# A change to a kernel

A Trainium2 kernel in Tile for eight cores. Each change is traced through the code before it is run; then its result is given, and at the end why.

## The inputs

From the reference program:

~~~python
kernel_name = 'mk_metaformer_d1_conv_nchw96_cbf418'
~~~

The reference program's inputs, by name, type and shape, before any split over the cores:

~~~text
x: bfloat16 [4, 96, 256, 256]
L0_conv_Wv: bfloat16 [96, 96]
L0_conv_bv: bfloat16 [96]
L0_conv_Wqk: bfloat16 [192, 96]
L0_conv_bqk: bfloat16 [192]
L0_conv_Wm1: bfloat16 [2, 256]
L0_conv_bm1: bfloat16 [256]
L0_conv_Wm2: bfloat16 [256, 3]
L0_conv_bm2: bfloat16 [3]
L0_conv_Wdw: bfloat16 [96, 1, 5, 5]
L0_conv_bdw: bfloat16 [96]
L0_conv_Wp: bfloat16 [96, 96]
L0_conv_bp: bfloat16 [96]
L0_ffn_W1: bfloat16 [384, 96]
L0_ffn_b1: bfloat16 [384]
L0_ffn_W2: bfloat16 [96, 384]
L0_ffn_b2: bfloat16 [96]
~~~

## The kernel

This version passes the check below.

~~~python
import numpy as np
import concourse.bass as bass
from concourse import mybir
from concourse.kernels.custom_comms.mesh import tile_mesh_allgather_device
from concourse.replica_groups import get_cc_xor_peer_info
BF = mybir.dt.bfloat16
F16 = mybir.dt.float16
F32 = mybir.dt.float32
I16 = mybir.dt.int16
I32 = mybir.dt.int32
ALU = mybir.AluOpType
ACT = mybir.ActivationFunctionType
AX = mybir.AxisListType
C = 96
HID = 384
NB = 16
T = 2048
SCALE = 32.0 ** -0.5
CHUNKS = [(s,) for s in range(16)]
EARLY = {"x", "sqa", "vc", "q", "k", "vt", "P", "am", "av", "ar", "rf", "rbf", "Rb"}
BOUNDS = (float(np.exp(38.0)), float(np.exp(30.0)), 40.0)
MAGIC = 1.5 * 2.0 ** 31
def input_shard_spec():
    return {"x": (("core_a", "core_b"), None, None, None)}
def _consts():
    ident = np.eye(128, dtype=np.float32)
    d = -(np.arange(15) - 7).astype(np.float32)
    v = np.sign(d) * np.log1p(np.abs(d))
    rel = np.stack([np.repeat(v, 15), np.tile(v, 15)]).astype(np.float32)
    p = np.arange(128)
    my, mx, w2 = (p % 64) // 8, p % 8, p // 64
    n = np.arange(64)
    ny, nx = n // 8, n % 8
    same_c = ((mx[:, None] < 4) == (nx[None] < 4)) | (w2[:, None] == 0)
    same_r = (my[:, None] < 4) == (ny[None] < 4)
    sel = np.zeros((128, 16, 32), np.float32)
    for j in range(16):
        sel[p, j, 2 * j + w2] = 1.0
    flags = np.zeros((2, 128), np.float32)
    flags[1] = 1.0
    return ident, rel, same_c.astype(np.float32), (~same_r).astype(np.float32), sel, flags
def kernel(tc, ins, outs):
    nc = tc.nc
    out = outs[0]
    x = ins["x"]
    hh = nc.sync.partition_id() % 2
    hh = nc.sync.snap(hh)
    ident_c, rel_c, samec_c, diffr_c, sel_c, flags_c = _consts()
    d_ident = nc.inline_tensor(ident_c, name="c_ident")
    d_rel = nc.inline_tensor(rel_c, name="c_rel")
    d_samec = nc.inline_tensor(samec_c, name="c_samec")
    d_diffr = nc.inline_tensor(diffr_c, name="c_diffr")
    d_sel = nc.inline_tensor(sel_c.reshape(128, 512), name="c_sel")
    d_flags = nc.inline_tensor(flags_c, name="c_flags")
    from contextlib import ExitStack
    es = ExitStack()
    with es:
        cp = es.enter_context(tc.tile_pool(name="consts", bufs=1))
        pp = es.enter_context(tc.tile_pool(name="psum", bufs=1, space=bass.MemoryType.PSUM))
        dp = es.enter_context(tc.tile_pool(name="dram", bufs=1, space=bass.MemoryType.DRAM))
        def W(shape, dt, tag, bufs=1):
            return (pools.get("guarded") or (wpb if tag in EARLY else pools["late"])).tile(shape, dt, name=tag, tag=tag, bufs=bufs)
        def PS(tag=None, bufs=None, shape=(128, 512), dt=F32):
            n = int(np.prod(shape[1:]))
            v = pp.tile([128, 512 if dt == F32 else 1024], dt, name="bank", tag="bank", bufs=8)[:shape[0], :n]
            if len(shape) == 3:
                v = v.rearrange("p (a b) -> p a b", b=shape[2])
            return v
        ident = cp.tile([128, 128], BF, name="ident")
        idf16 = cp.tile([128, 128], F16, name="idf16")
        sel = cp.tile([128, 16, 32], BF, name="sel")
        flag = cp.tile([128, 1], F32, name="flag")
        nflag = cp.tile([128, 1], F32, name="nflag")
        ones = cp.tile([128, 1], BF, name="ones")
        pools = {}
        es2 = es.enter_context(ExitStack())
        wpb = es2.enter_context(tc.tile_pool(name="early", bufs=1))
        def load_rows(dst, i0, n):
            xi = x[0]
            if i0 + n <= 126:
                nc.sync.dma_start(dst, xi[:, bass.ds(hh * 128 + (2 + i0), n), :])
            elif i0 >= 126:
                nc.sync.dma_start(dst, xi[:, bass.ds(hh * (-128) + (128 + i0 - 126), n), :])
            else:
                k = 126 - i0
                load_rows(dst[:, 0:k], i0, k)
                load_rows(dst[:, k:n], 126, n - k)
        first_x = {}
        for s_ in range(2):
            first_x[s_] = W([C, T], BF, "x", 3)
            load_rows(first_x[s_][:].rearrange("c (r w) -> c r w", w=256), 2 + 8 * s_, 8)
        stage_pool = tc.tile_pool(name="stage", bufs=1)
        sp = stage_pool.__enter__()
        idst = sp.tile([128, 128], F32, name="idst")
        nc.sync.dma_start(idst[:], d_ident[:, :])
        nc.vector.tensor_copy(ident[:], idst[:])
        nc.vector.tensor_copy(idf16[:], idst[:])
        nc.vector.memset(ones[:], 1.0)
        nc.sync.dma_start(flag[:], d_flags[bass.ds(hh, 1), :].rearrange("a p -> p a"))
        nc.vector.tensor_scalar(nflag[:], flag[:], -1.0, 1.0, op0=ALU.mult, op1=ALU.add)
        gacc = cp.tile([128, NB, 6], F32, name="gacc")
        gmax = cp.tile([C, 64], F32, name="gmax")
        gval = cp.tile([128, 3], F32, name="gval")
        glim = cp.tile([128, 3], F32, name="glim")
        gbit = cp.tile([128, 3], BF, name="gbit")
        gmine = cp.tile([1, 16], F32, name="gmine")
        gall = cp.tile([1, 8, 16], F32, name="gall")
        gsum = cp.tile([1, 1], F32, name="gsum")
        gint = cp.tile([1, 1], I32, name="gint")
        nc.gpsimd.memset(gmax[:], 0.0)
        nc.gpsimd.memset(gval[:], 0.0)
        nc.gpsimd.memset(gmine[:], 0.0)
        for i, b in enumerate(BOUNDS):
            nc.gpsimd.memset(glim[:, i:i + 1], b)
        relt = sp.tile([2, 225], F32, name="relt")
        nc.sync.dma_start(relt[:], d_rel[:, :])
        wm1r = sp.tile([2, 256], BF, name="wm1r")
        nc.sync.dma_start(wm1r[:], ins["L0_conv_Wm1"][:, :])
        wm1 = sp.tile([2, 256], F32, name="wm1")
        nc.vector.tensor_copy(wm1[:], wm1r[:])
        bm1r = sp.tile([128, 2], BF, name="bm1r")
        nc.sync.dma_start(bm1r[:], ins["L0_conv_bm1"][:].rearrange("(i p) -> p i", p=128))
        bm1 = sp.tile([128, 2], F32, name="bm1")
        nc.vector.tensor_copy(bm1[:], bm1r[:])
        wm2r = sp.tile([128, 2, 3], BF, name="wm2r")
        nc.sync.dma_start(wm2r[:], ins["L0_conv_Wm2"][:, :].rearrange("(i p) h -> p i h", p=128))
        wm2 = sp.tile([128, 2, 3], F16, name="wm2")
        nc.vector.tensor_copy(wm2[:], wm2r[:])
        bm2r = sp.tile([128, 3], BF, name="bm2r")
        nc.sync.dma_start(bm2r[:], ins["L0_conv_bm2"][:].partition_broadcast(128))
        hid = sp.tile([128, 2, 15, 15], F32, name="hid")
        for i in range(2):
            ps = PS(shape=(128, 225))
            nc.tensor.matmul(ps[:], wm1[:, i * 128:(i + 1) * 128], relt[:], start=True, stop=True)
            nc.scalar.activation(hid[:, i].rearrange("p a b -> p (a b)"), ps[:], ACT.Relu, bias=bm1[:, i:i + 1])
        mc = sp.tile([128, 64], F32, name="mc")
        mr_ = sp.tile([128, 64], F32, name="mr_")
        nc.sync.dma_start(mc[:], d_samec[:, :])
        nc.sync.dma_start(mr_[:], d_diffr[:, :])
        wT = {}
        for nm, key, bkey, r0 in (("q", "L0_conv_Wqk", "L0_conv_bqk", 0), ("k", "L0_conv_Wqk", "L0_conv_bqk", 96), ("v", "L0_conv_Wv", "L0_conv_bv", 0)):
            raw = sp.tile([C, C], BF, name="raw" + nm)
            nc.sync.dma_start(raw[:], ins[key][r0:r0 + C, :])
            s = sp.tile([C, 1], F32, name="rs" + nm)
            nc.vector.tensor_reduce(s[:], raw[:], AX.X, ALU.add)
            nc.vector.tensor_scalar(s[:], s[:], -1.0 / C, None, op0=ALU.mult)
            cen = sp.tile([C, C], F16, name="cen" + nm)
            nc.vector.tensor_scalar(cen[:], raw[:], s[:, 0:1], None, op0=ALU.add)
            ps = PS(shape=(C, C))
            nc.tensor.matmul(ps[:], cen[:], idf16[:C, :C], start=True, stop=True)
            w = cp.tile([128, C], F16, name="wT" + nm)
            nc.vector.memset(w[C:128, :], 0.0)
            nc.vector.tensor_copy(w[:C, :], ps[:])
            br = sp.tile([C + 1, C], BF, name="br" + nm)
            nc.sync.dma_start(br[C:C + 1, :], ins[bkey][r0:r0 + C].rearrange("(a o) -> a o", a=1))
            nc.vector.tensor_copy(w[C:C + 1, :], br[C:C + 1, :])
            wT[nm] = w
        rawp = sp.tile([C, C], BF, name="rawp")
        nc.sync.dma_start(rawp[:], ins["L0_conv_Wp"][:, :])
        ps = PS(shape=(C, C))
        nc.tensor.matmul(ps[:], rawp[:], ident[:C, :C], start=True, stop=True)
        wpT = cp.tile([128, C], BF, name="wpT")
        nc.vector.memset(wpT[C:128, :], 0.0)
        nc.vector.tensor_copy(wpT[:C, :], ps[:])
        bdw = sp.tile([C, 1], BF, name="bdw")
        nc.sync.dma_start(bdw[:], ins["L0_conv_bdw"][:].rearrange("(o a) -> o a", a=1))
        bpr = sp.tile([C, 1], BF, name="bpr")
        nc.sync.dma_start(bpr[:], ins["L0_conv_bp"][:].rearrange("(o a) -> o a", a=1))
        ps = PS(shape=(C, 1))
        nc.tensor.matmul(ps[:], wpT[:C, :], bdw[:], start=True, stop=True)
        cvec = cp.tile([C, 1], F32, name="cvec")
        nc.vector.tensor_tensor(cvec[:], ps[:], bpr[:], op=ALU.add)
        h8 = sp.tile([128, 2, 2, 8, 15, 8], F16, name="h8")
        for b0 in range(8):
            nc.vector.tensor_copy(h8[:, 0, :, b0], hid[:, :, :, b0:b0 + 8])
            nc.vector.tensor_tensor(h8[:, 1, :, b0], hid[:, :, :, b0:b0 + 8], h8[:, 0, :, b0], op=ALU.subtract)
        w1T = cp.tile([128, HID], F16, name="w1T")
        w2T = cp.tile([128, 3, C], F16, name="w2T")
        b1 = cp.tile([128, 3], F32, name="b1")
        b2 = cp.tile([C, 1], F32, name="b2")
        w1r = [sp.tile([128, C], BF, name="w1r%d" % i) for i in range(3)]
        for i in range(3):
            nc.sync.dma_start(w1r[i][:], ins["L0_ffn_W1"][i * 128:(i + 1) * 128, :])
        w2r = sp.tile([C, HID], BF, name="w2r")
        nc.sync.dma_start(w2r[:], ins["L0_ffn_W2"][:, :])
        b1r = sp.tile([128, 3], BF, name="b1r")
        nc.sync.dma_start(b1r[:], ins["L0_ffn_b1"][:].rearrange("(i p) -> p i", p=128))
        b2r = sp.tile([C, 1], BF, name="b2r")
        nc.sync.dma_start(b2r[:], ins["L0_ffn_b2"][:].rearrange("(p a) -> p a", a=1))
        def ffn_weights():
            def q_mul_tile(dst_f16, src):
                nc.vector.tensor_copy(dst_f16, src)
                nc.vector.tensor_scalar(dst_f16.bitcast(I16), dst_f16.bitcast(I16), MAGIC, MAGIC, op0=ALU.add, op1=ALU.subtract)
            nc.vector.memset(w1T[C:128, :], 0.0)
            for i in range(3):
                rq = sp.tile([128, C], F16, name="w1q%d" % i)
                q_mul_tile(rq[:], w1r[i][:])
                ps = PS(shape=(C, 128), dt=F16)
                nc.tensor.transpose(ps[:], rq[:], idf16[:])
                nc.vector.tensor_copy(w1T[:C, i * 128:(i + 1) * 128], ps[:])
            rq = sp.tile([C, HID], F16, name="w2q")
            q_mul_tile(rq[:], w2r[:])
            for i in range(3):
                ps = PS(shape=(128, C), dt=F16)
                nc.tensor.transpose(ps[:], rq[:, i * 128:(i + 1) * 128], idf16[:C, :C])
                nc.vector.tensor_copy(w2T[:, i, :], ps[:])
            b1h = sp.tile([128, 4], F16, name="b1h")
            nc.vector.tensor_copy(b1h[:, 0:3], b1r[:])
            nc.vector.tensor_copy(b1h[:C, 3:4], b2r[:])
            nc.vector.tensor_scalar(b1h[:, 0:3].bitcast(I16), b1h[:, 0:3].bitcast(I16), MAGIC, MAGIC, op0=ALU.add, op1=ALU.subtract)
            nc.vector.tensor_scalar(b1h[:C, 3:4].bitcast(I16), b1h[:C, 3:4].bitcast(I16), MAGIC, MAGIC, op0=ALU.add, op1=ALU.subtract)
            nc.vector.tensor_copy(b1[:], b1h[:, 0:3])
            nc.vector.tensor_copy(b2[:], b1h[:C, 3:4])
        EB = cp.tile([128, 4, 3, 64], BF, name="EB")
        bias_ps = []
        def bias_sums(n0, n1):
            if n0 == 0:
                bias_ps.append(PS(shape=(64, 64, 3)))
            psb = bias_ps[0]
            for n in range(n0, n1):
                ny, nx = n // 8, n % 8
                for i in range(4):
                    nc.tensor.matmul(psb[:, n, :], h8[:, i // 2, i % 2, 7 - nx, 7 - ny:15 - ny, :].rearrange("p a b -> p (a b)"), wm2[:, i % 2, :], start=(i == 0), stop=(i == 3))
        def bias_table():
            psb = bias_ps[0]
            bsum = sp.tile([128, 64, 3], F32, name="bsum")
            nc.vector.tensor_tensor(bsum[:64], psb[:], bm2r[:64].unsqueeze(1).to_broadcast([64, 64, 3]), op=ALU.add)
            psb = PS(shape=(128, 64, 3))
            nc.tensor.matmul(psb[64:128].rearrange("p n h -> p (n h)"), idst[:64, :64], bsum[:64].rearrange("p n h -> p (n h)"), start=True, stop=True)
            nc.vector.tensor_copy(bsum[64:128], psb[64:128])
            bh = sp.tile([128, 3, 64], F32, name="bh")
            bt3 = sp.tile([128, 3, 64], F32, name="bt3")
            lbs = [sp.tile([128, 3, 64], F32, name="lb%d" % i) for i in range(3)]
            rowf = sp.tile([128, 64], F32, name="rowf")
            nc.vector.tensor_scalar(rowf[:], mr_[:], flag[:, 0:1], None, op0=ALU.mult)
            nc.vector.tensor_scalar(rowf[:], rowf[:], -1.0, 1.0, op0=ALU.mult, op1=ALU.add)
            nc.vector.tensor_copy(bh[:], bsum[:].rearrange("p n h -> p h n"))
            b3 = [128, 3, 64]
            nc.vector.tensor_reduce(gval[:, 2:3], bh[:].rearrange("p h n -> p (h n)"), AX.X, ALU.max)
            nc.sync.dma_start(LBd[:, 0], bh[:])
            both = sp.tile([128, 64], F32, name="both")
            nc.vector.tensor_tensor(both[:], mc[:], rowf[:], op=ALU.mult)
            nc.scalar.activation(EB[:, 0].rearrange("p h n -> p (h n)"), bh[:].rearrange("p h n -> p (h n)"), ACT.Exp)
            for i, m_ in ((1, mc), (2, rowf), (3, both)):
                nc.vector.tensor_scalar(m_[:], m_[:], 100.0, -100.0, op0=ALU.mult, op1=ALU.add)
                bt3 = lbs[i - 1]
                nc.vector.tensor_tensor(bt3[:], bh[:], m_[:].unsqueeze(1).to_broadcast(b3), op=ALU.add)
                nc.sync.dma_start(LBd[:, i], bt3[:])
                nc.scalar.activation(EB[:, i].rearrange("p h n -> p (h n)"), bt3[:].rearrange("p h n -> p (h n)"), ACT.Exp)
        sels = sp.tile([128, 16, 32], F32, name="sels")
        nc.sync.dma_start(sels[:].rearrange("p a b -> p (a b)"), d_sel[:, :])
        nc.vector.tensor_copy(sel[:], sels[:])
        wdr = sp.tile([C, 5, 5], BF, name="wdr")
        nc.sync.dma_start(wdr[:].rearrange("c a b -> c (a b)"), ins["L0_conv_Wdw"][:, 0, :, :].rearrange("c a b -> c (a b)"))
        Z = [dp.tile([C, 3, 20, 2, 32], BF, name="Zd%d" % i) for i in range(2)]
        def put_z(i, w):
            wi = sp.tile([C, 3, 20, 2, 16, 2], BF, name="wi%d" % i)
            for t in range(3):
                for par in range(2):
                    for q in range(2):
                        nc.vector.tensor_copy(wi[:, t, :, par, :, q], w[:, 5 - 2 * t - par + q])
            nc.sync.dma_start(Z[i][:].rearrange("c t r p s -> c (t r p s)"), wi[:].rearrange("c t r p s q -> c (t r p s q)"))
        wz = sp.tile([C, 7, 20, 16], BF, name="wz")
        wf = wz[:].rearrange("c d r s -> c d (r s)")
        nc.vector.memset(wz[:], 0.0)
        for dx in range(5):
            for dy in range(5):
                d = 5 - dx
                o = 16 * dy
                nc.vector.tensor_copy(wf[:, d, o:o + 15 * 17 + 1:17], wdr[:, dy, dx:dx + 1].to_broadcast([C, 16]))
        put_z(0, wz)
        CW = cp.tile([128, 3, 32, 128], BF, name="CWt")
        def load_cw(zt, r0, r1, g0=0, g1=32):
            for c_ in range(3):
                for t in range(3):
                    src = zt[:, t, r0:r1].rearrange("(g c) r p s -> c (r p) g s", c=3)[c_]
                    nc.sync.dma_start(CW[c_ * 40 + 2 * r0:c_ * 40 + 2 * r1, t, g0:g1, c_ * 32:c_ * 32 + 32], src[:, g0:g1])
        def late_taps():
            wl = sp.tile([C, 7, 20, 16], BF, name="wl")
            nc.vector.tensor_copy(wl[:].rearrange("c d r s -> c (d r s)"), wz[:].rearrange("c d r s -> c (d r s)"))
            for (r, s) in ((14, 10), (14, 11), (15, 11), (12, 12), (13, 12), (13, 13)):
                nc.vector.tensor_scalar(wl[:, :, r, s], wl[:, :, r, s], nflag[:C, 0:1], None, op0=ALU.mult)
            wfl = sp.tile([C, 5, 5], F32, name="wfl")
            nc.vector.tensor_scalar(wfl[:], wdr[:], flag[:C, 0:1], None, op0=ALU.mult)
            for (r, s, dy) in ((12, 10, 4), (11, 11, 4), (12, 11, 3), (15, 12, 1), (16, 12, 0), (15, 13, 0)):
                for dx in range(5):
                    d = 5 - dx
                    nc.vector.tensor_tensor(wl[:, d, r, s:s + 1], wl[:, d, r, s:s + 1], wfl[:, dy, dx:dx + 1], op=ALU.add)
            put_z(1, wl)
            stage_pool.__exit__(None, None, None)
            pools["late"] = es2.enter_context(tc.tile_pool(name="late", bufs=1, reuse_waits="tile"))
        LBd = dp.tile([128, 4, 3, 64], F32, name="LBd")
        Vd = dp.tile([C, 132, 2, 130], BF, name="Vd")
        CVd = [dp.tile([C, 16, 2, 128], BF, name="CVd%d" % u) for u in range(8)]
        Rd = [dp.tile([C, 64], BF, name="Rd%d" % s) for s in range(16)]
        every = [nc.dram_tensor("every%d" % c, [8, C, len(bs) * T], BF) for c, bs in enumerate(CHUNKS)]
        mhalf = cp.tile([128, 16], F32, name="mhalf")
        nc.vector.memset(mhalf[:], -0.5)
        xs_t = [cp.tile([128, T], F16, name="xs%d" % i) for i in range(2)]
        ao_t = [cp.tile([128, 8, 256], BF, name="ao%d" % i) for i in range(5)]
        cv_t = [cp.tile([128, 8, 2, 128], BF, name="cv%d" % i) for i in range(2)]
        xe = sp.tile([128, 1024], F16, name="xe")
        tt_t = [cp.tile([128, T], F16, name="tt%d" % i) for i in range(2)]
        ts_t = [cp.tile([128, 128], F16, name="ts%d" % i) for i in range(2)]
        ta_t = [cp.tile([128, 128], F16, name="ta%d" % i) for i in range(2)]
        te = sp.tile([128, 128], F16, name="te")
        pick = cp.tile([128, 16, C], F16, name="pick")
        nc.vector.tensor_copy(pick[:], idf16[:, 0:16].unsqueeze(2).to_broadcast([128, 16, C]))
        for t_ in ts_t + ta_t + [te]:
            nc.gpsimd.memset(t_[:], 0.0)
        xc_t = [cp.tile([C, 512], F16, name="xc%d" % i) for i in range(2)]
        ci_t = cp.tile([128, 32, 130], BF, name="ci")
        for t_ in xs_t + [xe]:
            nc.gpsimd.memset(t_[C:128, :].bitcast(F32), 0.0)
            nc.gpsimd.memset(t_[C:C + 1, :], 1.0)
        def clear_pads(part):
            if part == 0:
                nc.gpsimd.memset(CW[:].rearrange("p a b c -> p (a b c)").bitcast(F32), 0.0)
                nc.gpsimd.memset(ci_t[96:128].rearrange("p a b -> p (a b)").bitcast(F32), 0.0)
            if part == 1:
                for t_ in ao_t:
                    nc.gpsimd.memset(t_[C:128].rearrange("p a b -> p (a b)").bitcast(F32), 0.0)
            if part == 2:
                for t_ in cv_t:
                    nc.gpsimd.memset(t_[C:128].rearrange("p a b c -> p (a b c)").bitcast(F32), 0.0)
                for t_ in tt_t:
                    nc.gpsimd.memset(t_[C:128, :].bitcast(F32), 0.0)
        cen = cp.tile([C, C], F16, name="cen")
        nc.vector.tensor_scalar(cen[:], idf16[:C, :C], 1.0 / C, None, op0=ALU.subtract)
        def evac(e, o, i):
            if e == "v":
                nc.vector.tensor_copy(o, i)
            else:
                nc.scalar.activation(o, i, ACT.Copy)
        class Stats:
            def __init__(self, xt, sq, nch, eps, ts, tag):
                self.__dict__.update(xt=xt, sq=sq, nch=nch, eps=eps, ts=ts, tag=tag)
            def mm(self):
                self.st = st = PS(shape=(128, 2, self.nch))
                for c in range(self.nch):
                    sl = slice(c * 128, (c + 1) * 128)
                    nc.tensor.matmul(st[:, 0, c:c + 1], self.xt[:, sl], ones[:C, :], start=True, stop=True)
                    nc.tensor.matmul(st[:, 1, c:c + 1], self.sq[:, sl], ones[:C, :], start=True, stop=True)
            def small(self):
                nch, tag, st = self.nch, self.tag, self.st
                m = W([128, 16], F32, tag + "m", 2)
                v = W([128, 16], F32, tag + "v", 2)
                self.rr = rr = W([128, 32], F16, tag + "r", 2)
                nc.vector.tensor_scalar(m[:, :nch], st[:, 0, :], 1.0 / C, None, op0=ALU.mult)
                nc.vector.tensor_tensor(v[:, :nch], m[:, :nch], m[:, :nch], op=ALU.mult)
                nc.vector.scalar_tensor_tensor(v[:, :nch], st[:, 1, :], 1.0 / C, v[:, :nch], op0=ALU.mult, op1=ALU.subtract)
                nc.vector.tensor_scalar(v[:, :nch], v[:, :nch], 0.0, self.eps, op0=ALU.max, op1=ALU.add)
                nc.gpsimd.tensor_tensor(rr[:, :nch], v[:, :nch], mhalf[:, :nch], op=ALU.pow)
            def fin(self):
                k = self.nch
                tp = PS(shape=(32, 128), dt=F16)
                nc.tensor.transpose(tp[:k, :], self.rr[:, :k], idf16[:])
                nc.vector.tensor_copy(self.ts[:k, :], tp[:k, :])
            def spread(self, k):
                pr = PS(shape=(C, 512))
                for c in range(4):
                    nc.tensor.matmul(pr[:, c * 128:(c + 1) * 128], pick[:, 4 * k + c, :], self.ts[:], start=True, stop=True)
                return pr
        def vtile():
            vc = W([C, 2216], BF, "vc", 1)
            def view(o):
                return vc[:, o:o + 2080].rearrange("c (r q i) -> c r q i", q=2, i=130)
            return vc, view
        def v_store(vc, view, n, dst_rows):
            nc.gpsimd.tensor_copy(view(0)[:, :n, :, 1:3], view(129)[:, :n, :, 0:2])
            v = view(0)
            nc.gpsimd.tensor_copy(v[:, :n, 0, 0:1], v[:, :n, 0, 2:3])
            nc.gpsimd.tensor_copy(v[:, :n, 1, 0:1], v[:, :n, 1, 1:2])
            nc.gpsimd.tensor_copy(v[:, :n, 0, 129:130], v[:, :n, 0, 128:129])
            nc.gpsimd.tensor_copy(v[:, :n, 1, 129:130], v[:, :n, 1, 127:128])
            for (i0, k0, m) in dst_rows:
                nc.gpsimd.dma_start(Vd[:, i0:i0 + m].rearrange("c r q i -> c (r q i)"), vc[:, k0 * 260:(k0 + m) * 260])
        class Ln1:
            def __init__(self, loads, nrows, ts, xs):
                self.n = nrows * 256
                self.ts, self.xs, self.nrows = ts, xs, nrows
                if "guarded" not in pools and loads[0][1] - 2 in (0, 8):
                    self.xt = first_x[(loads[0][1] - 2) // 8]
                    return
                self.xt = W([C, T], BF, "x", 3)
                xv = self.xt[:, :self.n].rearrange("c (r w) -> c r w", w=256)
                for (k, i0, m) in loads:
                    load_rows(xv[:, k:k + m], i0, m)
            def square(self):
                sq = W([C, T], BF, "sqa", 1)
                nc.gpsimd.tensor_tensor(sq[:, :self.n], self.xt[:, :self.n], self.xt[:, :self.n], op=ALU.mult)
                self.st = Stats(self.xt, sq, self.n // 128, 1e-6, self.ts, "a")
            def apply(self):
                n = self.n
                x3 = self.xt[:, :n].rearrange("c (r w) -> c r w", w=256)
                o3 = self.xs[:C, :n].rearrange("c (w r x) -> c r w x", w=32, x=8)
                def win(a):
                    return a[:, :, 4:252].rearrange("c r (w x) -> c r w x", x=8)
                for k in range(n // 512):
                    r3 = self.st.spread(k)[:].rearrange("c (r w) -> c r w", w=256)
                    xk, ok = x3[:, 2 * k:2 * k + 2], o3[:, 2 * k:2 * k + 2]
                    nc.vector.tensor_tensor(ok[:, :, 0:31, :], win(xk), win(r3), op=ALU.mult)
                    nc.vector.tensor_tensor(ok[:, :, 31, 0:4], xk[:, :, 252:256], r3[:, :, 252:256], op=ALU.mult)
                    nc.vector.tensor_tensor(ok[:, :, 31, 4:8], xk[:, :, 0:4], r3[:, :, 0:4], op=ALU.mult)
                    yield
        class Edge(Ln1):
            def __init__(self):
                Ln1.__init__(self, ((0, 0, 2), (2, 130, 2)), 4, te, xe)
            def v(self):
                vc, view = vtile()
                for k in range(2):
                    ps = PS(shape=(C, 512))
                    nc.tensor.matmul(ps[:].rearrange("c (r w x) -> c r w x", r=2, x=8), wT["v"][:], self.xs[:, 0:1024].rearrange("c (w r x) -> c r w x", w=32, x=8)[:, 2 * k:2 * k + 2], start=True, stop=True)
                    evac("a", view(3)[:, 2 * k:2 * k + 2, :, 0:128].rearrange("c r q i -> c r i q"), ps[:].rearrange("c (r i q) -> c r i q", r=2, q=2))
                v_store(vc, view, 4, ((0, 0, 2), (130, 2, 2)))
        class Band(Ln1):
            def __init__(self, s):
                self.s = s
                self.qkt = [None, None]
                Ln1.__init__(self, ((0, 2 + 8 * s, 8),), 8, ta_t[s % 2], xs_t[s % 2])
            def qk(self, hf):
                qk = self.qkt[hf] = {}
                for nm in ("q", "k"):
                    t_ = W([C, 1024], BF, nm, 2)
                    for e in range(2):
                        ps = PS(shape=(C, 512))
                        nc.tensor.matmul(ps[:], wT[nm][:], self.xs[:, hf * 1024 + e * 512:hf * 1024 + (e + 1) * 512], start=True, stop=True)
                        evac("a", t_[:, e * 512:(e + 1) * 512], ps[:])
                        yield
                    qk[nm] = t_
            def vpoly(self):
                xw = self.xs[:].rearrange("c (w r x) -> c r w x", w=32, x=8)
                vc, view = vtile()
                for k in range(4):
                    ps = PS(shape=(C, 512))
                    nc.tensor.matmul(ps[:].rearrange("c (r w x) -> c r w x", r=2, x=8), wT["v"][:], xw[:, 2 * k:2 * k + 2], start=True, stop=True)
                    evac("a", view(3)[:, 2 * k:2 * k + 2, :, 0:128].rearrange("c r q i -> c r i q"), ps[:].rearrange("c (r i q) -> c r i q", r=2, q=2))
                    yield
                v_store(vc, view, 8, ((2 + 8 * self.s, 0, 8),))
            def vtok(self):
                self.vt = vt = W([128, 16, C], BF, "vt", 2)
                for j0 in range(0, 16, 5):
                    nj = min(5, 16 - j0)
                    ps = PS(shape=(128, 5, C))
                    for j in range(nj):
                        nc.tensor.matmul(ps[:, j, :], self.xs[:, (j0 + j) * 128:(j0 + j + 1) * 128], wT["v"][:], start=True, stop=True)
                    evac("v", vt[:, j0:j0 + nj, :], ps[:, :nj, :])
                    yield
            def scores(self, hf):
                if hf == 0:
                    self.P = W([128, 3, 16, 64], BF, "P", 2)
                P, qk = self.P, self.qkt[hf]
                sps = [PS("s", 3, shape=(128, 8, 64)) for _ in range(3)]
                for j in range(8):
                    if j == 4:
                        yield
                    for w2 in range(2):
                        c0 = (2 * j + w2) * 64
                        for h in range(3):
                            nc.tensor.matmul(sps[h][w2 * 64:(w2 + 1) * 64, j, :], qk["k"][32 * h:32 * h + 32, c0:c0 + 64],
                                             qk["q"][32 * h:32 * h + 32, c0:c0 + 64], start=True, stop=True)
                for h in range(3):
                    nc.scalar.activation(P[:, h, hf * 8:hf * 8 + 8, :], sps[h][:], ACT.Exp, scale=SCALE, accum_out=gacc[:, self.s, hf * 3 + h:hf * 3 + h + 1])
                    e0 = 2 if self.s == NB - 1 else 0
                    nj = 8 if hf == 0 else 7
                    p1 = P[:, h, hf * 8:hf * 8 + nj, :]
                    nc.vector.tensor_tensor(p1, p1, EB[:, e0, h, :].unsqueeze(1).to_broadcast([128, nj, 64]), op=ALU.mult)
                    if hf == 1:
                        p2 = P[:, h, 15, :]
                        nc.vector.tensor_tensor(p2, p2, EB[:, e0 + 1, h, :], op=ALU.mult)
                yield
            def sums(self):
                P, s = self.P, self.s
                Rp = PS("pv", 2, shape=(C, 64))
                for j in range(16):
                    for h in range(3):
                        nc.tensor.matmul(Rp[32 * h:32 * h + 32, :], sel[:, j, :], P[:, h, j, :], start=(j == 0), stop=(j == 15), tile_position=(0, 32 * h))
                rf = W([C, 64], F32, "rf", 2)
                nc.vector.reciprocal(rf[:], Rp[:])
                nc.vector.tensor_tensor(gmax[:], gmax[:], rf[:], op=ALU.max)
                rbf = W([C, 64], BF, "rbf", 2)
                nc.vector.tensor_copy(rbf[:], rf[:])
                nc.sync.dma_start(Rd[s][:, :], rbf[:])
                self.Rb = Rb = W([C, 32, 64], BF, "Rb", 2)
                nc.sync.dma_start(Rb[:].rearrange("p a b -> p (a b)"), Rd[s][:, :].rearrange("(h w) n -> h (w n)", h=3).unsqueeze(1).to_broadcast([3, 32, T]))
            def guarded_scores(self, hf):
                if hf == 0:
                    self.P = W([128, 3, 16, 64], BF, "P", 2)
                    self.Rb = W([C, 32, 64], BF, "Rb", 2)
                    nc.gpsimd.memset(self.Rb[:], 1.0)
                P, qk = self.P, self.qkt[hf]
                e0 = 2 if self.s == NB - 1 else 0
                for h in range(3):
                    ps = PS(shape=(128, 8, 64))
                    for j in range(8):
                        for w2 in range(2):
                            c0 = (2 * j + w2) * 64
                            nc.tensor.matmul(ps[w2 * 64:(w2 + 1) * 64, j, :], qk["q"][32 * h:32 * h + 32, c0:c0 + 64],
                                             qk["k"][32 * h:32 * h + 32, c0:c0 + 64], start=True, stop=True)
                    t_ = W([128, 8, 64], F32, "gt", 2)
                    for (j0, j1, e) in ((0, 8, e0),) if hf == 0 else ((0, 7, e0), (7, 8, e0 + 1)):
                        nc.vector.scalar_tensor_tensor(t_[:, j0:j1], ps[:, j0:j1], SCALE, lbt[:, e, h, :].unsqueeze(1).to_broadcast([128, j1 - j0, 64]), op0=ALU.mult, op1=ALU.add)
                    mx = W([128, 8], F32, "gm", 2)
                    nc.vector.tensor_reduce(mx[:], t_[:], AX.X, ALU.max)
                    nc.vector.tensor_tensor(t_[:], t_[:], mx[:].unsqueeze(2).to_broadcast([128, 8, 64]), op=ALU.subtract)
                    nc.scalar.activation(t_[:], t_[:], ACT.Exp)
                    sm = W([128, 8], F32, "gs", 2)
                    nc.vector.tensor_reduce(sm[:], t_[:], AX.X, ALU.add)
                    nc.vector.reciprocal(sm[:], sm[:])
                    p_ = W([128, 8, 64], BF, "gp", 2)
                    nc.vector.tensor_tensor(p_[:], t_[:], sm[:].unsqueeze(2).to_broadcast([128, 8, 64]), op=ALU.mult)
                    ps = PS(shape=(128, 8, 64))
                    for j in range(8):
                        for w2 in range(2):
                            b = slice(w2 * 64, (w2 + 1) * 64)
                            nc.tensor.matmul(ps[b, j, :], p_[b, j, :], ident[b, b], start=True, stop=True, tile_position=(w2 * 64, w2 * 64))
                    evac("a", P[:, h, hf * 8:hf * 8 + 8, :], ps[:])
            def pv(self, hf):
                P, vt, Rb = self.P, self.vt, self.Rb
                self.ao = ao_t[self.s % 5]
                ao = self.ao[:C]
                for _ in range(1):
                    u = [PS("pv", 2, shape=(C, 8, 64)) for _ in range(2)]
                    for j in range(8):
                        if j == 4:
                            yield
                        jj = hf * 8 + j
                        for w2 in range(2):
                            for h in range(3):
                                nc.tensor.matmul(u[w2][32 * h:32 * h + 32, j, :], vt[w2 * 64:(w2 + 1) * 64, jj, 32 * h:32 * h + 32],
                                                 P[w2 * 64:(w2 + 1) * 64, h, jj, :], start=True, stop=True, tile_position=(w2 * 64, 32 * h))
                    yield
                    for w2 in range(2):
                        x0 = hf * 128 + w2 * 8 + 4
                        nj = 7 if (hf == 1 and w2 == 1) else 8
                        rb = Rb[:].rearrange("c (a t) n -> c a t n", t=2)[:, hf * 8:hf * 8 + 8, w2, :]
                        uu = u[w2][:]
                        uv = uu.rearrange("c j (r x) -> c j r x", x=8)
                        rv = rb.rearrange("c j (r x) -> c j r x", x=8)
                        ap0 = ao[:, :, x0:x0 + 8]
                        oap = bass.AP(ap0.tensor, ap0.offset, [list(ap0.ap[0]), [16, nj], list(ap0.ap[1]), list(ap0.ap[2])])
                        nc.vector.tensor_tensor(oap, uv[:, 0:nj], rv[:, 0:nj], op=ALU.mult)
                        if nj == 7:
                            u7 = uu[:, 7, :].rearrange("c (r x) -> c r x", x=8)
                            r7 = rb[:, 7, :].rearrange("c (r x) -> c r x", x=8)
                            nc.vector.tensor_tensor(ao[:, :, 252:256], u7[:, :, 0:4], r7[:, :, 0:4], op=ALU.mult)
                            nc.vector.tensor_tensor(ao[:, :, 0:4], u7[:, :, 4:8], r7[:, :, 4:8], op=ALU.mult)
            def proj_load(self):
                s = self.s
                self.cv = cv_t[self.s % 2]
                cv = self.cv[:C]
                u, r0 = s // 2, (s % 2) * 8
                nc.sync.dma_start(cv.rearrange("c r q i -> c (r q i)"), CVd[u][:, r0:r0 + 8].rearrange("c r q i -> c (r q i)"))
            def res_load(self):
                s = self.s
                self.xr = xr = W([C, T], BF, "xr", 2)
                load_rows(xr[:].rearrange("c (r w) -> c r w", w=256), 2 + 8 * s, 8)
            def proj(self):
                ao, cv, xr = self.ao, self.cv, self.xr
                self.x1 = x1 = W([C, T], F16, "x1", 4)
                for k in range(4):
                    ps = PS(shape=(C, 512))
                    nc.tensor.matmul(ps[:], wpT[:], ao[:, 2 * k:2 * k + 2, :].rearrange("c r w -> c (r w)"), start=True, stop=False)
                    nc.tensor.matmul(ps[:].rearrange("c (r i q) -> c r i q", r=2, q=2), wpT[:], cv[:, 2 * k:2 * k + 2].rearrange("c r q i -> c r i q"), start=False, stop=True)
                    sl = slice(k * 512, (k + 1) * 512)
                    nc.vector.scalar_tensor_tensor(x1[:, sl], ps[:], cvec[:, 0:1], xr[:, sl], op0=ALU.add, op1=ALU.add)
                    yield
                sq = W([C, T], BF, "sqb", 2)
                nc.gpsimd.tensor_tensor(sq[:], x1[:], x1[:], op=ALU.mult)
                self.st2 = Stats(x1, sq, 16, 1e-5, ts_t[self.s % 2], "b")
            def fin2(self):
                self.st2.fin()
            def ln2(self):
                x1 = self.x1
                self.tt = tt_t[self.s % 2]
                tt = self.tt[:C]
                for k in range(4):
                    sl = slice(k * 512, (k + 1) * 512)
                    ps = PS(shape=(C, 512))
                    pr = self.st2.spread(k)
                    nc.tensor.matmul(ps[:], cen[:], x1[:, sl], start=True, stop=True)
                    x1c = xc_t[k % 2]
                    nc.scalar.activation(x1c[:], pr[:], ACT.Copy)
                    nc.vector.tensor_tensor(tt[:, sl], ps[:], x1c[:], op=ALU.mult)
                    yield
                nc.vector.tensor_scalar(tt.bitcast(I16), tt.bitcast(I16), MAGIC, MAGIC, op0=ALU.add, op1=ALU.subtract)
                self.y = [None, None]
            def ffn1(self, k):
                self.y[k] = y = W([128, 3, 1024], F16, "y", 2)
                for i in range(3):
                    for e in range(2):
                        sl = slice(k * 1024 + e * 512, k * 1024 + (e + 1) * 512)
                        ps = PS(shape=(128, 512))
                        nc.tensor.matmul(ps[:], w1T[:, i * 128:(i + 1) * 128], self.tt[:, sl], start=True, stop=True)
                        evac("a", y[:, i, e * 512:(e + 1) * 512], ps[:])
                        yield
                    nc.vector.tensor_scalar(y[:, i], y[:, i], b1[:, i:i + 1], 0.0, op0=ALU.add, op1=ALU.max)
                    nc.vector.tensor_scalar(y[:, i].bitcast(I16), y[:, i].bitcast(I16), MAGIC, MAGIC, op0=ALU.add, op1=ALU.subtract)
            def ffn2(self, k):
                if k == 0:
                    self.z = W([C, T], F16, "z", 1)
                y, z, x1 = self.y[k], self.z, self.x1
                for e in range(2):
                    ps = PS(shape=(C, 512))
                    for i in range(3):
                        nc.tensor.matmul(ps[:], w2T[:, i, :], y[:, i, e * 512:(e + 1) * 512], start=(i == 0), stop=(i == 2))
                    evac("a", z[:, k * 1024 + e * 512:k * 1024 + (e + 1) * 512], ps[:])
                    yield
                if k == 1:
                    nc.vector.tensor_scalar(z[:], z[:], b2[:, 0:1], None, op0=ALU.add)
                    ob = x1[:].bitcast(BF)
                    (nc.vector if self.s >= 10 else nc.gpsimd).tensor_tensor(ob, x1[:], z[:], op=ALU.add)
                    if "guarded" in pools:
                        nc.sync.dma_start(again[:, self.s * T:(self.s + 1) * T], ob)
                    else:
                        nc.gpsimd.dma_start(out[0, :, 4 + 8 * self.s:12 + 8 * self.s, :].rearrange("c r w -> c (r w)"), ob)
        cvs = {}
        def conv_load(u):
            for c_ in range(3):
                src = Vd[:, 16 * u:16 * u + 20].rearrange("(g c) r q i -> c (r q) g i", c=3)[c_]
                nc.sync.dma_start(ci_t[c_ * 40:c_ * 40 + 40, :, :], src)
        def conv(u, g0, g1):
            for g4 in range(g0, g1):
                hf = g4 // 4
                if g4 % 4 == 0:
                    cvs[u] = W([C, 16, 128], BF, "co", 3)
                co = cvs[u]
                ps = PS(shape=(128, 4, 128))
                for gg in range(4):
                    g = g4 * 4 + gg
                    for t in range(3):
                        nc.tensor.matmul(ps[:, gg, :], CW[:, t, g, :], ci_t[:, g, t:t + 128], start=(t == 0), stop=(t == 2))
                    if gg == 1:
                        yield
                evac("a", co[:, g4 % 4 * 4:g4 % 4 * 4 + 4, :], ps[:C])
                if g4 % 4 == 3:
                    for c_ in range(3):
                        dst = CVd[u][:].rearrange("(g c) r q i -> c (r q) g i", c=3)[c_]
                        nc.sync.dma_start(dst[:, hf * 16:hf * 16 + 16], co[c_ * 32:c_ * 32 + 32, :, :])
                yield
        bands = {}
        def B(s):
            return bands.get(s)
        def run(*gens):
            gens = [g for g in gens if g is not None]
            while gens:
                for g in list(gens):
                    try:
                        next(g)
                    except StopIteration:
                        gens.remove(g)
        def proj_step(p):
            return 15 if p == 12 else 16 if p > 12 else p + 4
        def ffn_step(p):
            return 17 if p > 12 else proj_step(p) + 1
        def conv_parts(t):
            if t >= 14:
                return [(t - 8, 0, 8)] if t < 16 else []
            u, odd = (t - 2) // 2, t % 2
            return [(u, 4 * odd, 4 * odd + 4)] if 0 <= u < 7 else []
        def step(t):
            b0, b1_, b2_ = B(t), B(t + 1), B(t + 2)
            bps = [bands[p] for p in range(NB) if proj_step(p) == t]
            bfs = [bands[p] for p in range(NB) if ffn_step(p) == t]
            more, bfs = bfs[1:], bfs[:1]
            nbs = [bands[p] for p in range(NB - 1) if proj_step(p) == t + 1]
            pieces = [(u, g, g + 1) for (u, g0, g1) in conv_parts(t) for g in range(g0, g1)]
            per = len(pieces) // 4
            def cv(k):
                return seq(*[conv(*a) for a in pieces[per * k:per * (k + 1)]])
            def seq(*gens):
                for g in gens:
                    if g is not None:
                        yield from g
            def of(b, f, *a):
                return getattr(b, f)(*a) if b else None
            def each(bs, f, *a):
                return seq(*[getattr(b, f)(*a) for b in bs])
            if 0 <= t + 3 < NB and not B(t + 3):
                bands[t + 3] = Band(t + 3)
            run(of(b1_, "qk", 0), cv(0))
            for b in bfs:
                b.fin2()
            if b2_:
                b2_.st.mm()
                b2_.st.small()
            if t == -1:
                clear_pads(0)
                bias_sums(24, 64)
            hook(t, 0)
            run(of(b1_, "vpoly"), each(bps, "proj"))
            for b in nbs:
                b.res_load()
            hook(t, 1)
            if t == -1:
                bias_table()
            run(of(b1_, "scores", 0), each(bfs, "ln2"))
            if t == -2:
                bias_sums(0, 24)
            if b2_:
                b2_.st.fin()
            hook(t, 2)
            run(of(b1_, "qk", 1), of(b1_, "vtok"), cv(1))
            if t == 14:
                load_cw(Z[1], 11, 17, 0, 16)
            hook(t, 3)
            run(each(bfs, "ffn1", 0), seq(cv(2), cv(3)), of(b2_, "apply"))
            if t % 2 and 0 <= t - 1 <= 13:
                conv_load((t - 1) // 2)
            if t == 14:
                conv_load(7)
            for b in bps:
                b.st2.mm()
            hook(t, 4)
            run(of(b1_, "scores", 1), of(b0, "pv", 0))
            for b in bps:
                b.st2.small()
            hook(t, 5)
            run(each(bfs, "ffn1", 1), each(bfs, "ffn2", 0))
            if B(t + 3):
                B(t + 3).square()
            hook(t, 6)
            run(of(b0, "pv", 1))
            for b in nbs:
                b.proj_load()
            if b1_:
                b1_.sums()
            hook(t, 7)
            run(each(bfs, "ffn2", 1))
            if t == 14:
                load_cw(Z[1], 11, 17, 16, 32)
        def last_steps():
            b10, b11, b12, b13, b14, b15 = [bands[p] for p in range(10, 16)]
            def stats(b):
                b.st2.mm()
                b.st2.small()
            def parts(c, *ks):
                for k in ks:
                    for i in (2 * k, 2 * k + 1):
                        comm([], [c], i)
            def cv(g0, g1):
                yield from conv(7, g0, g1)
            comm([9], [], 0)
            run(b11.proj())
            b10.fin2()
            parts(8, 2)
            run(b10.ln2(), b12.proj())
            for b in (b13, b14):
                b.res_load()
            b13.proj_load()
            parts(8, 3)
            run(b10.ffn1(0), b15.pv(0))
            stats(b11)
            run(b10.ffn1(1), b15.pv(1))
            b11.fin2()
            stats(b12)
            parts(9, 0, 1)
            run(b10.ffn2(0), cv(0, 2))
            b12.fin2()
            run(b11.ln2(), cv(2, 5))
            flag_send()
            parts(9, 2, 3)
            run(b10.ffn2(1), cv(5, 8))
            b14.proj_load()
            comm([10], [], 0)
            run(b11.ffn1(0), b13.proj())
            b15.res_load()
            b15.proj_load()
            run(b11.ffn1(1), b12.ln2())
            stats(b13)
            parts(10, 0, 1)
            run(b11.ffn2(0), b14.proj())
            b13.fin2()
            run(b11.ffn2(1), b12.ffn1(0))
            stats(b14)
            comm([11], [], 0)
            parts(10, 2, 3)
            run(b12.ffn1(1), b13.ln2())
            b14.fin2()
            parts(11, 0, 1)
            run(b12.ffn2(0), b13.ffn1(0), b15.proj())
            run(b12.ffn2(1), b14.ln2())
            stats(b15)
            comm([12], [], 0)
            parts(11, 2, 3)
            run(b13.ffn1(1))
            b15.fin2()
            parts(12, 0, 1)
            run(b13.ffn2(0), b14.ffn1(0))
            run(b13.ffn2(1), b15.ln2())
            comm([13], [], 0)
            parts(12, 2, 3)
            run(b14.ffn1(1))
            parts(13, 0, 1)
            run(b14.ffn2(0), b15.ffn1(0))
            run(b14.ffn2(1))
            comm([14], [], 0)
            parts(13, 2, 3)
            run(b15.ffn1(1))
            parts(14, 0, 1)
            run(b15.ffn2(0))
            run(b15.ffn2(1))
            comm([15], [], 0)
            parts(14, 2, 3)
        def store(c, r):
            n, r0 = len(CHUNKS[c]) * 8, 132 * (r % 2) + 4 * (1 - r % 2) + 8 * CHUNKS[c][0]
            m = min(n, 256 - r0)
            for (a, k0, k1) in ((r0, 0, m), (0, m, n)):
                if k1 > k0:
                    nc.gpsimd.dma_start(out[r // 2, :, a:a + k1 - k0, :].rearrange("c r w -> c (r w)"), every[c][r][:, k0 * 256:k1 * 256])
        entered = []
        def comm(sends, recvs, piece):
            if not sends and not recvs:
                return
            for arm in tc.SwitchCoreId([mybir.EngineType.Pool], n=128):
                r = arm.logical % 8
                if r == 0:
                    if not entered:
                        cc.wait_entry_barrier(synchronizes=[every[0][:, :, :]])
                    for c in recvs:
                        if piece == 0:
                            cc.wait_inc(cc.sems[c], 80, acquire=[every[c][:, :, :]])
                        if piece:
                            store(c, piece)
                for c in sends:
                    if r:
                        p = get_cc_xor_peer_info(arm.logical, r)
                        cc.remote_dma(every[c][r], bands[c].x1[:].bitcast(BF), remote_sem=cc.sems[c], pid=p.peer_pid,
                                      routing_id=p.peer_routing_id, dma_engine_mask=p.peer_dma_mask)
            entered.append(1)
        def hook(t, piece):
            sends = [p for p in range(NB) if ffn_step(p) + 1 == t] if piece == 0 else []
            recvs = [p for p in range(NB) if ffn_step(p) + 2 - piece // 4 == t]
            comm(sends, recvs, (piece + 4) % 8)
        def flag_send():
            nc.vector.tensor_reduce(gval[:, 0:1], gacc[:].rearrange("p a b -> p (a b)"), AX.X, ALU.max)
            nc.vector.tensor_reduce(gval[:C, 1:2], gmax[:], AX.X, ALU.max)
            nc.vector.tensor_tensor(gbit[:], gval[:], glim[:], op=ALU.is_gt)
            ps = PS(shape=(1, 3))
            nc.tensor.matmul(ps[:], ones[:], gbit[:], start=True, stop=True)
            nc.vector.tensor_copy(gmine[:, 0:3], ps[:])
            cc.remote_dma_broadcast_einops(gall[:], gmine[:], remote_sem=cc.sems[16], repeat="R p f -> S p R f")
        def flag_read():
            cc.wait_inc(cc.sems[16], 16, acquire=[gall[:]])
            nc.vector.tensor_reduce(gsum[:], gall[:].rearrange("p a b -> p (a b)"), AX.X, ALU.add)
            nc.vector.tensor_copy(gint[:], gsum[:])
            return nc.values_load(gint[:, :], min_val=0, max_val=128 * 3 * 8, skip_runtime_bounds_check_because="a count of at most 128 * 3 * 8 flags")
        with tc.collective(replica_groups=[list(range(8))], sems=len(CHUNKS) + 1, shared_outs=[e[:, :, :] for e in every] + [gall[:]]) as cc:
            with tc.manual_schedule(engines={mybir.EngineType.PE, mybir.EngineType.Activation, mybir.EngineType.DVE, mybir.EngineType.Pool, mybir.EngineType.SP}):
                for t in range(-3, NB - 1):
                    step(t)
                    if t == -3:
                        bands[1] = Band(1)
                    if t == -2:
                        ed = Edge()
                    if t == -1:
                        load_cw(Z[0], 0, 20)
                        ed.square()
                        clear_pads(1)
                    if t == 0:
                        ed.st.mm()
                        ed.st.small()
                        ed.st.fin()
                        run(ed.apply())
                        ed.v()
                        clear_pads(2)
                        ffn_weights()
                        late_taps()
                last_steps()
                unsafe = flag_read()
                for c in (15,):
                    for k in range(8):
                        comm([], [c], k)
        es2.close()
        again = dp.tile([C, NB * T], BF, name="again")
        again_all = dp.tile([8, C, NB * T], BF, name="again_all")
        with tc.If(unsafe != 0):
            with tc.tile_pool(name="guarded", bufs=1) as gpool:
                pools["guarded"] = gpool
                lbt = gpool.tile([128, 4, 3, 64], F32, name="lbt")
                for w2 in range(2):
                    for i in range(4):
                        for h in range(3):
                            nc.sync.dma_start(lbt[w2 * 64:(w2 + 1) * 64, i, h, :], LBd[w2 * 64:(w2 + 1) * 64, i, h, :].rearrange("m n -> n m"))
                for s_ in range(NB):
                    b = Band(s_)
                    b.square()
                    b.st.mm()
                    b.st.small()
                    b.st.fin()
                    run(b.apply())
                    run(b.vtok())
                    for hf in range(2):
                        run(b.qk(hf))
                        b.guarded_scores(hf)
                        run(b.pv(hf))
                    b.proj_load()
                    b.res_load()
                    run(b.proj())
                    b.st2.mm()
                    b.st2.small()
                    b.fin2()
                    run(b.ln2())
                    for k in range(2):
                        run(b.ffn1(k))
                        run(b.ffn2(k))
                tile_mesh_allgather_device(tc, again_all[:], again[:], replica_groups=[list(range(8))])
                for r in range(8):
                    r0 = 4 + 128 * (r % 2)
                    m = min(128, 256 - r0)
                    for (a, k0, k1) in ((r0, 0, m), (0, m, 128)):
                        if k1 > k0:
                            nc.sync.dma_start(out[r // 2, :, a:a + k1 - k0, :].rearrange("c r w -> c (r w)"), again_all[r][:, k0 * 256:k1 * 256])
~~~

## The check

Each version is built for the chip and then run in the instruction-level simulator with its race detector on. The run must end, and the outputs must be finite and agree with the reference within bounds. A version can fail by a data race, a semaphore race, a deadlock, NaN or inf, wrong values, a read of memory that it has not written, or a refusal by the build. The simulator fills memory that was never written with NaN and refuses most reads of bytes that still belong to an earlier tile. Tile gives a tile its slot at its first write; tiles of one tag take their slots in the order in which the code first writes them, while other ready work may be reordered; a deadlock over slots is found when the kernel is built. The race detector takes semaphore waits and drains, with what follows from them, as order. Queue order serves between TensorE's matmuls and transposes, except in the row-tile case below; on another engine it does not order a compute instruction's write after an earlier compute instruction's read, whatever the distance. It also counts as data races, when nothing orders them, two engines on one PSUM bank and 32-partition quadrant, reads included; two matmuls from different row tiles of one tiling mode into one bank and quadrant; and two Pool instructions in which different Q7 cores both read or both write the same 16 partitions, the cores being counted from each operand's start partition. A wait on an engine's compute instruction covers its earlier compute instructions. Most reads of SBUF or PSUM bytes last written under another tensor's name are refused, padding included.

## Change 1, to the kernel above

~~~diff
--- before.py
+++ after.py
@@ -639,6 +639,7 @@
                         nc.sync.dma_start(dst[:, hf * 16:hf * 16 + 16], co[c_ * 32:c_ * 32 + 32, :, :])
                 yield
         bands = {}
+        edge = []
         def B(s):
             return bands.get(s)
         def run(*gens):
@@ -687,6 +688,8 @@
             if t == -1:
                 clear_pads(0)
                 bias_sums(24, 64)
+            if t == 0:
+                edge[0].square()
             hook(t, 0)
             run(of(b1_, "vpoly"), each(bps, "proj"))
             for b in nbs:
@@ -699,18 +702,25 @@
                 bias_sums(0, 24)
             if b2_:
                 b2_.st.fin()
+            if t == 1:
+                edge[0].st.fin()
             hook(t, 2)
             run(of(b1_, "qk", 1), of(b1_, "vtok"), cv(1))
             if t == 14:
                 load_cw(Z[1], 11, 17, 0, 16)
             hook(t, 3)
-            run(each(bfs, "ffn1", 0), seq(cv(2), cv(3)), of(b2_, "apply"))
+            run(each(bfs, "ffn1", 0), seq(cv(2), cv(3)), of(b2_, "apply"), edge[0].apply() if t == 1 else None)
+            if t == 1:
+                edge[0].v()
             if t % 2 and 0 <= t - 1 <= 13:
                 conv_load((t - 1) // 2)
             if t == 14:
                 conv_load(7)
             for b in bps:
                 b.st2.mm()
+            if t == 0:
+                edge[0].st.mm()
+                edge[0].st.small()
             hook(t, 4)
             run(of(b1_, "scores", 1), of(b0, "pv", 0))
             for b in bps:
@@ -852,17 +862,11 @@
                     if t == -3:
                         bands[1] = Band(1)
                     if t == -2:
-                        ed = Edge()
+                        edge.append(Edge())
                     if t == -1:
                         load_cw(Z[0], 0, 20)
-                        ed.square()
+                    if t == 1:
                         clear_pads(1)
-                    if t == 0:
-                        ed.st.mm()
-                        ed.st.small()
-                        ed.st.fin()
-                        run(ed.apply())
-                        ed.v()
                         clear_pads(2)
                         ffn_weights()
                         late_taps()
~~~

### Trace

1. The diff, hunk by hunk.
 - `edge = []`: a Python list, filled later.
 - Step 0, after `b2_.st.small()`: `edge[0].square()`, which allocates tag "sqa" (bufs 1), runs on Pool and reads the Edge "x" tile.
 - Step 1, after `b2_.st.fin()`: `edge[0].st.fin()`, which takes a PSUM bank, reads the Edge "ar" tile and writes `te`.
 - Step 1: `edge[0].apply()` joins the run with `b2_.apply`, then `edge[0].v()` (tags "bank", "vc"; DMA into `Vd`).
 - Step 0, before hook 4: Edge `st.mm` and `st.small` ("bank", "am", "av", "ar").
 - Main loop: the Edge object goes into the list at t = -2. `clear_pads(1)`, `clear_pads(2)`, `ffn_weights()` and `late_taps()` run after step 1; clear_pads(1) formerly ran after step -1, the other three after step 0.

2. Python names. `edge[0]` is first used in step 0, and `edge.append(Edge())` runs after step -2. `Stats` is created in `square()` at step 0, before `st.mm` there. In step 1 `apply()` is a generator, and at other steps the argument is None, which `run` filters. Nothing is undefined.

3. Tag "sqa", one slot. Could the moved square find the slot held by a tile that is freed only later?
 - Step -1 ends with Band 2's square. Step 0 runs `b2_.st.mm()` for Band 2, the last reader, then the Edge square, then the Edge `st.mm`, then at its end Band 3's square.
 - The first-write order is Band 2, Edge, Band 3, and each predecessor's matmuls stand earlier in PE's order than anything that depends on the next square. There is no cycle, and the order is simpler than before, when the Edge square preceded Band 2's matmuls in the text.

4. Tag "x", three slots. The Edge tile now lives until step 1.
 - first_x[0], first_x[1] and Edge fill three slots by the end of step -2. Band 2 (step -1) takes first_x[0]'s slot, since Band 0's `apply` ran in step -2. Band 3 (step 0) takes first_x[1]'s, freed by Band 1's `apply` in step -1.
 - Band 4's load opens step 1. Live then are Edge and Band 3, while Band 2's `apply` ran in step 0, so one slot is free.
 - Suppose instead that slots rotate strictly and Band 4 must take Edge's. The SP queue would then stall until the Edge `apply` in step 1. Does that `apply` need a later SP instruction? It needs `te` (PE transpose and DVE copy), statistics made in step 0, and the already loaded x. The DVE and PE work before it in step 1 is Band 2's qk, vpoly and scores, vtok, Band 3's statistics, and the rounds of Band 3's `apply` that the run takes ahead of Edge's; none of these needs an SP transfer issued after Band 4's load. The next SP work there is `conv_load(0)`, which follows. Even this case makes progress.

5. Tags "am", "av", "ar", two slots. In order: Band 2 small (step 0), Edge small (step 0), Band 3 small (step 1). Band 2's rr is read by `b2_.st.fin()` in step 0, so Band 3 takes its slot while Edge's rr stays live until `edge[0].st.fin()` in step 1. Two are live, and two exist.

6. PSUM. The Edge statistics bank is written and then read by `small` at once. `fin` takes a bank and copies it out directly. In step 1 the run holds one spread bank for Band 3 and one for Edge at a time; ffn1 is empty (`ffn_step` is at least 5), and `conv_parts(1)` gives u = -1 and so nothing. The bank held by `bias_ps` ended in step -1. Each PS tile is a whole bank, so PE and DVE do not meet in one bank under Tile's dependencies.

7. `Vd` and conv. `conv_load(0)` in step 1 reads rows 0 to 19.
 - Bands 0 and 1 supply rows 2 to 17; Band 2's vpoly, early in step 1, supplies 18 to 25. Edge supplies 0 and 1 by `((0, 0, 2), (130, 2, 2))`.
 - Is Edge's DMA now too late? `edge[0].v()` stands directly before `conv_load((t - 1) // 2)`, so the read is traced after the write and Tile puts the DMA wait between them. Rows 130 and 131 are first read in step 14.
 - "vc" has one slot: Band 2's store, then Edge, then Band 3 in step 2. The Activation writes of Edge wait for Band 2's `v_store` DMAs, which come earlier on the Pool queue.

8. `xe` and `te` lie in the stage pool. `apply` with n = 1024 makes two trips, k = 0 and 1, covering rows 0 to 3, windows 0 to 30 and the split window 31, so all 1024 columns of `xe[:C]` are written. Rows 96 and up were set by the memsets near its allocation. `te[:8]` is written by `fin`, the rest is zero, and `pick` indices reach 7. All of this ends before `late_taps()` closes the stage pool.

9. The late pool now opens after step 1. Does step 0 or 1 call `W` with a tag outside EARLY? "co" is first asked for at t = 2 (u = 0), "xr" at t = 3, "x1" at t = 4. In step 1 only "x", "sqa", "vc", "q", "k", "vt", "P", "a*", "rf", "rbf" and "Rb" are used, all EARLY. No KeyError follows. The first late tile, `co` in step 2, may wait on stage tiles, whose readers (`put_z`, `ffn_weights` and `edge.v` among them) all stand earlier.

10. Pads. `clear_pads(1)` zeroes `ao_t[C:128]` after step 1. `pv` wrote `ao_t[:C]` in steps 0 and 1, partitions 0 to 95, disjoint from 96 to 127. The first full-height read is `proj` in step 4 (`proj_step(0)` = 4). `clear_pads(2)` covers `cv_t` (first filled by `proj_load` in step 3) and `tt_t` (first read in step 5). No full-height read meets unwritten bytes.

11. Weights. `w1T`, `w2T`, `b1` and `b2` are first read in step 5, and `Z[1]` in step 14 by `load_cw(Z[1], 11, 17, 0, 16)`. The move by one step leaves margin. `load_cw(Z[0], 0, 20)` still follows `clear_pads(0)`.

12. Pool neighbours. The Trainium skill's GPSIMD page states that consecutive Pool instructions do not order the Q7 cores against each other. The moved square starts at partition 0 like its neighbours, so core k meets the same 16 partitions, and its output is a fresh tile. The pad memsets start at partition 96, as they did before the change.

13. Weighing. No place fails. The riskiest new access is the read of `Vd` rows 0 and 1 by `conv_load(0)`, closed by `edge[0].v()` standing just before it; next is Band 4's x slot, closed by Band 2's `apply` in step 0. The forecast is that the version passes.

Verdict before the run: it passes the check (chance of passing: 89 in 100).

### Result

The version passed the check.

## Why change 1 passed

A near version deadlocked:

~~~text
concourse.bass_interp.DeadlockException: Deadlock detected!
Tile sqa_1411 (needed by I-1412, InstTensorTensor from kernel.py::391) is waiting for a slot of tag 'sqa' (without tag= or offset=, a tile's tag is its name) of pool 'early' (bufs=1); all of that tag's slots are held by sqa_1146.
If the tiles on a line above must be live at the same time, raise bufs= for their tag or give some of them another tag.
Core 0, ins I-1542, InstMatmult from kernel.py::343 deadlocked waiting for instruction I-1412, InstTensorTensor from kernel.py::391 to complete in instruction I-1542
[cut]
~~~

From that version to this one:

~~~diff
--- before.py
+++ after.py
@@ -691,7 +691,4 @@
             if t == 0:
                 edge[0].square()
-            if t == 1:
-                edge[0].st.mm()
-                edge[0].st.small()
             hook(t, 0)
             run(of(b1_, "vpoly"), each(bps, "proj"))
@@ -722,4 +719,7 @@
             for b in bps:
                 b.st2.mm()
+            if t == 0:
+                edge[0].st.mm()
+                edge[0].st.small()
             hook(t, 4)
             run(of(b1_, "scores", 1), of(b0, "pv", 0))
~~~

It could most easily have broken at tag "sqa", which has one slot: `sq = W([C, T], BF, "sqa", 1)`. In step 0 two squares follow Band 2's: `edge[0].square()`, and Band 3's `B(t + 3).square()` near the end. Band 3's tile gets the slot only when Edge's matmuls in `st.mm()` have read Edge's tile. In this version `edge[0].st.mm()` stands before hook 4 of step 0, ahead of Band 3's square and of Band 3's own matmuls in step 1. The kernel's `tc.manual_schedule` lists PE and Pool, so the written order holds.

The near version had `edge[0].st.mm()` in step 1, after `b2_.st.mm()`, which there is Band 3's. PE therefore met Band 3's matmul first. It waited for Band 3's square, the square for the slot, and the slot for Edge's matmuls further down PE's order. The message shows this ring up to the slot's holder: I-1542, a matmul, waits for I-1412, a tensor_tensor (on Pool by the code), whose sqa_1411 waits for the slot held by sqa_1146; the last link, to Edge's matmuls behind I-1542 on PE, follows from the code. That sqa_1411 is Band 3's and sqa_1146 Edge's is likely, since the message does not name the objects. The deciding rule is that a slot's last reader must not stand behind, on an in-order engine, work needing the slot's next tile; it follows from the code and the message.

On a chip. No chip run of this version is shown, and a pass in the simulator leaves that open.

The trace in hindsight. The forecast was right. Step 3 decided it: it put the squares in the order Band 2, Edge, Band 3, and ruled out the ring with "each predecessor's matmuls stand earlier in PE's order". The near version's run breaks exactly that condition.



Step 4's alternative, that slots of "x" rotate strictly, is a guess about the allocator; the step does not rest on it, as Band 2's `apply` frees a slot in step 0. The pass settles for the simulator the doubts on the "x" and "a" slots, the `Vd` rows, the later pads and weights, and the late pool's opening. Step 13 ranked `Vd` as riskiest, while step 3 had closed the "sqa" risk.

To carry over. When a producer is moved onto a one-slot tag under a manual schedule, list the tiles of that tag in write order and check that each tile's last reader precedes, on its engine, the first instruction there that depends on the next tile.
